# A change to a kernel

A Trainium2 kernel in raw Bass. Each change is traced through the code before it is run; then its result is given, and at the end why.

## The inputs

From the reference program:

~~~python
kernel_name = 'mk_adaln_ffn_d2_seqx_r8_ae1ce8'
~~~

The reference program's inputs, by name, type and shape:

~~~text
x: float32 [64, 32, 512]
cond_128: float32 [64, 128]
fside_S_0: float32 [32]
L0_cond_W0: float32 [128, 128]
L0_cond_b0: float32 [128]
L0_cond_W1: float32 [128, 128]
L0_cond_b1: float32 [128]
L0_cond_W2: float32 [128, 8]
L0_cond_b2: float32 [8]
L0_cond_weight: float32 [8, 32, 32, 1]
L0_cond_bias_k: float32 [8, 32]
L0_ffn_gate_q: int32 [1376, 512]
L0_ffn_gate_scale: float32 [1376]
L0_ffn_gate_A: float32 [512, 32]
L0_ffn_gate_B: float32 [32, 1376]
L0_ffn_up_q: int32 [1376, 512]
L0_ffn_up_scale: float32 [1376]
L0_ffn_up_A: float32 [512, 32]
L0_ffn_up_B: float32 [32, 1376]
L0_ffn_down_q: int32 [512, 1376]
L0_ffn_down_scale: float32 [512]
L0_ffn_down_A: float32 [1376, 32]
L0_ffn_down_B: float32 [32, 512]
L1_cond_weight: float32 [32, 8, 9]
L1_cond_c_weight: float32 [32, 128]
L1_ffn_weight: float32 [512, 512]
~~~

## The kernel

This version passes the check below. Parts that the changes do not touch are left out, as marked.

~~~python
from contextlib import ExitStack
from concourse import mybir
F32 = mybir.dt.float32
F32R = mybir.dt.float32r
BF16 = mybir.dt.bfloat16
I32 = mybir.dt.int32
ACT = mybir.ActivationFunctionType
ALU = mybir.AluOpType
AX_X = mybir.AxisListType.X
AX_XY = mybir.AxisListType.XY
P = 128
B, S, H = 64, 32, 512
TOKENS = B * S
I = 1376
R = 32
EXPERTS = 8
TAPS, PAD = 9, 4
CONV_GROUPS = 4
Q_ZERO, Q_STEP, LR_SCALE = 7.5, 0.005, 0.02
FP8_MAX, AMAX_MIN = 448.0, 1e-12
HC = H // P
HALF = H // 2
IC = -(-I // P)
GROUPS = TOKENS // P
GB = P // S
TILE = 512
TILES = TOKENS // TILE
TG = TILE // P
PHASES = 16
PLACES = H // PHASES
EDGE = 2 * PAD
CG = S // CONV_GROUPS
PAIRS = CONV_GROUPS // 2
STEPS = ((4, 6, 6),) + ((8, 8),) * (TILES - 2) + ((8, 6, 2),)
RING = 8
BUFS = 3
WARM = (4, 2, 1, 6, 2)
LRC = R * I // P
MIX_BANK, BIAS_BANK = 5, 4
FIRST_BANK = (6, 3, 7, MIX_BANK)
EARLY = 6
XT = 12
CONV_BANKS = 4
LATE = GROUPS - TG
ACCUMULATED = (0, 1, 2, 3)
FUSED = (4, 5, 6, 8, 9, 12, 13)
LEAD = (4,)
BEHIND_STEP = {0: (5,), 1: (6,), 3: (8,), 4: (9,), 5: (12,), 6: (13,)}
BY_ACT = (1, 3, 4, 5, 7, 8)
ACT_BUFS = 3
BIAS_ON_PE = (14, 15)
BIAS_BY_POOL = (5, 7, 9, 11)
POOL_LAG = 3
X_MAX = GROUPS
X_REST, X_LAST, W_MAX, W_ALL = X_MAX + 1, X_MAX + 2, X_MAX + 3, X_MAX + 3 + H // P + 1
LAST_BANKS = (3, 5)
LAST_COLUMNS = TILE // 2
W_SPREAD = 5
W_EACH = 3
W_STEPS = 4
ROUND_SCALE, ROUND_MIN = 2.0 ** 20, 1.5 * 2.0 ** 14
COND_WIDTHS = (B, P, P, EXPERTS, 1, 1, EXPERTS, 1, 1)
PARTS = 4
STACKED = PARTS * EXPERTS
SPARE = 1856
COND_AT = tuple(sum(COND_WIDTHS[:n]) for n in range(len(COND_WIDTHS)))
COND_COLS = sum(COND_WIDTHS)
OB = P // S
def width(ic):
    return min(P, I - ic * P)
def build(nc, x, cond_pack, cond_w, cond_w_rest, bias_k, gate_q, up_q, gate_s, up_s,
          lr_a, lr_b, down_q, down_s, down_a, down_b, conv_w, ctx_w, fside, ffn_w,
          batch_mask, ident_in, turned, edges, ffn_turned, bias_row, lr_b_rows, out):
    with ExitStack() as ctx:
        def sb(name, shape, dt, stack=ctx):
            return stack.enter_context(nc.sbuf_tensor(name, shape, dt))
        def sem(name):
            return ctx.enter_context(nc.semaphore(name))
        ps = ctx.enter_context(nc.psum_tensor("ps", [P, 8, 512], F32))
# ... lines 80 to 88 left out
        y_buf = sb("y_buf", [P, 2, H], F32)
# ... lines 90 to 99 left out
        mix = sb("mix", [P, GROUPS, P], F32)
        a_buf = sb("a_buf", [P, 2, TILE], F32)
        b_buf = sb("b_buf", [P, 2, TILE], F32)
        gate_sc = sb("gate_sc", [P, IC], F32)
# ... lines 104 to 110 left out
        up_w = sb("up_w", [P, HC * I], F32R, phase1)
        h_hi = sb("h_hi", [P, IC, TILE], F32R, phase1)
        h_lo = sb("h_lo", [P, IC, TILE], F32R, phase1)
        phase1.close()
        early = ExitStack()
# ... lines 116 to 158 left out
        phase2.close()
        def plain(ap):
            return ap.bitcast(F32)
        def slot_buffers(ap, count):
            parts = CONV_GROUPS + PAIRS
            return [ap[:, n * parts * P:(n + 1) * parts * P].rearrange("p (s q) -> p s q", q=P) for n in range(count)]
        xt = slot_buffers(xt_own[:], 3)
        for wide in (x1_hi, x1_lo):
            xt += slot_buffers(plain(wide[:]).rearrange("p c t -> p (c t)"), 2)
        xt += slot_buffers(plain(lr_b4[:]).rearrange("p m n -> p (m n)"), 3)
        for pair in (a_buf, b_buf):
            xt += slot_buffers(pair[:].rearrange("p m n -> p (m n)"), 1)
        scaled = [pair[:].rearrange("p m n -> p (m n)") for pair in (a_buf, b_buf)] + [xt_own[:, 0:2 * H]]
        above = y_buf[:].rearrange("p m n -> p (m n)").bitcast(BF16).rearrange("p (n q) -> p n q", n=2)
        above = [above[:, 0], above[:, 1], xt_own[:, 2 * H:3 * H].bitcast(BF16)]
# ... lines 174 to 210 left out
        aggb_mm, aggb_ready = sem("aggb_mm"), sem("aggb_ready")
        row_mm, row_ready, row_stored, row_in = sem("row_mm"), sem("row_ready"), sem("row_stored"), sem("row_in")
        ctx_mm, ctx_sum, ctx_full = sem("ctx_mm"), sem("ctx_sum"), sem("ctx_full")
        ctx_hi, ctx_ready = sem("ctx_hi"), sem("ctx_ready")
# ... lines 215 to 227 left out
        silu_ready, h_ready = sem("silu_ready"), sem("h_ready")
        h_hi_ready, h_lo_ready = sem("h_hi_ready"), sem("h_lo_ready")
        down_mm = sem("down_mm")
        sum_ready, s4_hi_ready = sem("sum_ready"), sem("s4_hi_ready")
# ... lines 232 to 234 left out
        yq_ready, y_ready = sem("yq_ready"), sem("y_ready")
# ... lines 236 to 256 left out
        def slot_width(n):
            kind, ic = slots[n]
            return H if kind == "down" else HC * width(ic)
        def slot(n):
            return x_nat[:, GROUPS - RING + n % RING, 0:slot_width(n)].bitcast(I32)
        def slot_values(n):
            return slot(n).rearrange("p (m n) -> p m n", m=2) if slots[n][0] == "down" else slot(n)
        def slot_dram(n):
            kind, ic = slots[n]
            a = {"gate": gate_q, "up": up_q, "down": down_q}[kind]
            return a[:, H * ic:H * ic + slot_width(n)]
        def slot_weights(n):
            kind, ic = slots[n]
            if kind == "down":
                return down_w[:, ic, :, 0:HALF]
            w = {"gate": gate_w[:], "up": up_w[:]}[kind]
            return w[:, H * ic:H * ic + slot_width(n)]
        def bank(ic, n):
            return 4 * (ic % 2) + n
        split_buf = [a_buf[:, 1, :], b_buf[:, 1, :], a_buf[:, 0, :], b_buf[:, 0, :]]
        p_swap, p_sum = a_buf[:, 1, :], b_buf[:, 1, :]
        high_rows, low_rows = (slice(0, 64), slice(64, P)), (slice(64, P), slice(0, 64))
        t4 = [h_hi[:, IC - 1, :], h_lo[:, IC - 1, :]]
        steps = [(t, sum(STEPS[t][:n]), k) for t in range(TILES) for n, k in enumerate(STEPS[t])]
        last_step = [max(n for n, step in enumerate(steps) if step[0] == t) for t in range(TILES)]
        def flat(ap):
            return ap.rearrange("p f q -> p (f q)")
        def fused(g):
            return g in FUSED
        def accumulated(g):
            return g in ACCUMULATED
        def moved_by_act(g):
            return fused(g) or accumulated(g)
        def evicted_before(g, by_act):
            return sum(moved_by_act(e) == by_act for e in range(g))
        def wait_evicted(engine, g):
            if moved_by_act(g):
                engine.wait_ge(o_act, evicted_before(g + 1, True))
            else:
                engine.wait_ge(o_dve, evicted_before(g + 1, False))
        conv_bias = mix_kept
        def counted(n, slots_of):
            return sum(e in slots_of for e in range(n + 1))
        bias_by_dve = [n for n in range(GROUPS) if n not in BIAS_ON_PE + BIAS_BY_POOL]
        def wait_moved(engine, n):
            if n in BIAS_ON_PE:
                engine.wait_ge(z_act, counted(n, BIAS_ON_PE))
            elif n in BIAS_BY_POOL:
                engine.wait_ge(z_raw, counted(n, BIAS_BY_POOL))
            else:
                engine.wait_ge(z_dve, counted(n, bias_by_dve))
        def wait_complete(engine, n):
            if n in BIAS_BY_POOL:
                engine.wait_ge(z_pool, counted(n, BIAS_BY_POOL))
            else:
                wait_moved(engine, n)
        def slot_bias(n):
            bias = conv_bias[:, n * S:(n + 1) * S].rearrange("p (c o) -> p c o", o=CG)
            return bias.unsqueeze(1).to_broadcast([P, PHASES, CONV_GROUPS, CG])
        def slot_columns(buf, n):
            t, j = divmod(n, GB)
            return buf[:, t, :, j * S:(j + 1) * S]
        def conv_bank(n):
            return ps[:, n % CONV_BANKS, :].rearrange("p (c f o) -> p f c o", c=CONV_GROUPS, f=PHASES)
        def last_half(r):
            return ps[:, LAST_BANKS[r], r * LAST_COLUMNS:(r + 1) * LAST_COLUMNS]
        def conv_columns(n):
            return slot_columns(t_t, n).rearrange("p f (c o) -> p f c o", c=CONV_GROUPS)
        def halves(s, n):
            return s[:, n % 2, :].rearrange("p (v c r) -> p v c r", v=2, c=2)
        def part_rows(p, m, v):
            return p[(2 * m + v) * R:(2 * m + v + 1) * R]
        def out_rows(g):
            return out[g * P:(g + 1) * P, :]
        def x_tile(dram, t):
            return dram[t * TILE:(t + 1) * TILE, :].rearrange("(g p) h -> p g h", p=P)
        def mix_cells(src, q, b, g0, g1):
            cells = src[q * S:(q + 1) * S, :].rearrange("p (o g b) -> p b g o", g=GROUPS, b=GB)[:, b, g0:g1]
            blocks = mix[b * S:(b + 1) * S, g0:g1, b * S:(b + 1) * S].rearrange("p g (o q) -> p q g o", q=OB)[:, q]
            return blocks, cells
        row_sb = y_buf[0:B, 0, P:P + S]
        def store(engine, g, done):
            t, gi = divmod(g, TG)
            rows = x_nat[:, g, :].rearrange("p (k n) -> p k n", n=PLACES)
            engine.dma_start(turned[t].rearrange("p (k g n) -> p k g n", g=TG, n=PLACES)[:, :, gi, :],
                             rows).then_inc(done, 16)
            edge = edges[t].rearrange("p (k g n) -> p k g n", g=TG, n=PLACES)[:, :, gi, :]
            for at, into, of in ((0, 1, 0), (PAD, 0, 1)):
                engine.dma_start(edge[:, at:at + PAD, into:into + PLACES - 1],
                                 rows[:, at:at + PAD, of:of + PLACES - 1]).then_inc(done, 16)
        block = ctx.enter_context(nc.Block())
        @block.sync
        def _(sp):
# ... lines 350 to 356 left out
            def load_slot(n):
                if n >= RING:
                    sp.wait_ge(q_ready, n - RING + 1)
                sp.dma_start(slot(n), slot_dram(n)).then_inc(q_in[n % RING], 16)
# ... lines 361 to 372 left out
            sp.dma_start(lr_b_rows.rearrange("m v r (c n) -> (r c) m v n", n=LRC),
                         plain(lr_b_parts[:])).then_inc(lrb_stored, 16)
            sp.wait_ge(lrb_stored, 16)
            for half in range(2):
                sp.dma_start(plain(lr_b4[half * 2 * R:(half + 1) * 2 * R]),
                             lr_b_rows.rearrange("m v r n -> (v r) m n")).then_inc(lrb_laid, 16)
            sp.dma_start(down_sb[:], down_s).then_inc(down_in, 16)
# ... lines 380 to 395 left out
            def load(n):
# ... lines 397 to 403 left out
                if n == 10:
                    sp.wait_ge(h_lo_ready, TILES * IC)
                if n >= LATE:
                    sp.wait_ge(stored_late, 3 * 16 * TG)
# ... lines 408 to 425 left out
            def load_ffn(half):
                for q in range(TG):
                    sp.dma_start(ffn_rows[half][q * PLACES:(q + 1) * PLACES],
                                 ffn_turned.rearrange("(f n) h -> n f h", n=PLACES)[
                                     :, half * PHASES // 2:(half + 1) * PHASES // 2, :]).then_inc(ffn_laid, 16)
# ... lines 431 to 445 left out
        def _(pe):
            mm = nc.tensor.matmul
            def keep_clock(n):
                for _ in range(n):
                    mm(ps[:, 7, :], warm_ones[:, 0:P], warm_ones[:], start=True, stop=True)
# ... lines 451 to 476 left out
            def condition(t):
                pe.wait_ge(x_in[t], 16)
                for c in range(HC):
                    to = FIRST_BANK[c] if t == 0 else c
                    if to == MIX_BANK:
                        pe.wait_ge(mix_saved, 1)
                    for g in range(t * TG, (t + 1) * TG):
                        last = mm(ps[:, to, (g % TG) * P:(g % TG + 1) * P], x_nat[:, g, c * P:(c + 1) * P],
                                  mix[:, g, :], start=True, stop=True)
                    last.then_inc(cond_mm, 1)
            def down_turn(t, j):
                n = t * TG + j
                pe.wait_ge(s4_ready, n + 1)
                pe.wait_ge(yq_ready, n + 1)
                mm(ps[:, 5 + 2 * (j % 2), 0:P], s4[:, n % 2, :], ident_r[:], start=True, stop=True).then_inc(turn_mm, 1)
            def down_low_rank(t, j):
                n = t * TG + j
                pe.wait_ge(t4d_ready, n + 1)
                mm(ps[:, 4 + 2 * (j % 2), :], t4d[:, j * P:(j + 1) * P], down_b4[:],
                   start=True, stop=True).then_inc(down_l_mm, 1)
            def mixed_between(t, j):
                return j == TG - 1 and t + 1 < TILES
            def spread_bias():
                pe.wait_ge(ctx_ready, 2)
                pe.wait_ge(u_ready, TILES * IC)
                mm(ps[:, 3, :], ctx_pick[:], ctx_rhs[:].rearrange("p n o -> p (n o)"),
                   start=True, stop=True).then_inc(bias_mm, 1)
            def down(t, j):
# ... lines 505 to 510 left out
                for ic in range(IC):
                    k = width(ic)
                    if t == TILES - 1 and j == 0 and ic == 5:
                        spread_bias()
                    if j == 0:
                        pe.wait_ge(h_lo_ready, t * IC + ic + 1)
                        if t == 0:
                            pe.wait_ge(q_ready, 2 * IC + ic + 1)
                    if j > 0 and ic == (0 if mixed_between(t, j) else 4):
                        down_turn(t, j - 1)
                    if j > 0 and ic == 8:
                        down_low_rank(t, j - 1)
                    for part in (h_hi, h_lo):
                        first, end = ic == 0 and part is h_hi, ic == IC - 1 and part is h_lo
                        for m in range(2):
                            last = mm(ps[:, 4 + 2 * (j % 2) + m, 0:HALF + R], part[0:k, ic, j * P:(j + 1) * P],
                                      down_w[0:k, ic, m, :], start=first, stop=end)
                last.then_inc(down_mm, 1)
            def low_rank_a(c, part):
                return mm(ps[:, bank(0, 1), :], lr_a_w[:, c].rearrange("p m v r -> p (m v r)"), part[:, c, :],
                          start=c == 0 and part is x1_hi, stop=c == HC - 1 and part is x1_lo)
            def quantised_part(t, ic, m, c, part):
                if t == 0 and c == 0 and part is x1_hi:
                    pe.wait_ge(q_ready, 2 * ic + m + 1)
                w = (gate_w, up_w)[m]
                k = width(ic)
                last = mm(ps[0:k, bank(ic, 2 * m), :], w[:, H * ic + c * k:H * ic + (c + 1) * k], part[:, c, :],
                          start=c == 0 and part is x1_hi, stop=c == HC - 1 and part is x1_lo)
                if c == HC - 1 and part is x1_lo:
                    last.then_inc(q_mm, 1)
            def quantised_chunk(t, ic, m, c):
                quantised_part(t, ic, m, c, x1_hi)
                quantised_part(t, ic, m, c, x1_lo)
            def quantised(t, ic, m):
                for c in range(HC):
                    quantised_chunk(t, ic, m, c)
            def low_rank(t, ic, m):
                mm(ps[0:width(ic), bank(ic, 2 * m + 1), :], lr_b4[:, m, ic * P:ic * P + width(ic)], t4[m],
                   start=True, stop=True).then_inc(l_mm, 1)
            def spread(col, to, mm_sem):
                mm(to, amax[:, col:col + 1].to_broadcast([P, P]), ident[:], start=True, stop=True).then_inc(mm_sem, 1)
# ... lines 552 to 594 left out
            def context():
                pe.wait_ge(ctx_in, 3 * 16)
                for m in range(2):
                    last = mm(ps[m * B:(m + 1) * B, 3, 0:S], cond_sb, stage_ctx_w[:], start=True, stop=True)
                last.then_inc(ctx_mm, 1)
# ... lines 600 to 677 left out
            def keep_clock_late(n):
                for _ in range(n):
                    mm(ps[:, 7, :], t16[:, 0, 0, :], flat(t16[:, 0, 0:TG, :]), start=True, stop=True)
# ... lines 681 to 688 left out
            def add_input(g):
                if g >= 8:
                    wait_evicted(pe, g - 8)
                mm(ps[:, g % 8, :], diag[:], x_nat[:, g, :], start=True, stop=False).then_inc(add_mm, 1)
# ... lines 693 to 718 left out
        def _(act):
            copy, activation = ACT.Copy, nc.scalar.activation
            def load_table(n, func):
                activation(stat[:, 3 + n:4 + n], ones[0:B, 0:1], func)
# ... lines 723 to 740 left out
            def split_high(t, c):
                act.wait_ge(xs_ready, t * HC + c + 1)
                activation(x1_hi[:, c, :], split_buf[c], copy).then_inc(x1_hi_ready, 1)
            def split_mixed(t):
                for c in range(HC):
                    split_high(t, c)
            def swap_parts(t):
                act.wait_ge(p_mm, t + 1)
                for m in range(2):
                    for v in range(2):
                        last = activation(part_rows(p_swap, m, v), part_rows(ps[:, bank(0, 1), :], m, 1 - v), copy,
                                          scale=LR_SCALE)
                    last.then_inc(p_swapped, 1)
# ... lines 754 to 764 left out
            def spread_rest(q):
                act.wait_ge(mix_saved, 1)
                for b in range(GB):
                    activation(*mix_cells(mix_kept[:], q, b, TG, GROUPS), copy).then_inc(mix_rest, 1)
            def down_weights_high():
                act.wait_ge(down_in, 3 * 16)
                activation(down_w[:, :, 0, HALF:], stage_down_a[:], copy).then_inc(down_hi, 1)
                activation(down_b4[:], stage_down_b[:], copy).then_inc(down_hi, 1)
                activation(ident_r[:], ident[:], copy)
            def repeated_high(t):
                for m, rows in enumerate(high_rows):
                    act.wait_ge(p_sum_ready, 2 * t + m + 1)
                    activation(t4[m][rows], p_sum[rows], copy).then_inc(t4_hi_ready, 1)
            def convolution_high():
                act.wait_ge(conv_in, 16)
                act.wait_ge(ctx_in, 3 * 16)
                activation(ctx_pick[:], stage_mask[:, GROUPS:], copy).then_inc(ctx_ready, 1)
                act.wait_ge(ctx_full, 1)
                activation(ctx_rhs[:].rearrange("p n o -> p (n o)"), y_buf[:, 1, :], copy).then_inc(ctx_hi, 1)
            def sum_high(t, j):
                n = t * TG + j
                act.wait_ge(sum_ready, n + 1)
                if n >= 2:
                    act.wait_ge(turn_mm, n - 1)
                activation(halves(s4, n)[:, 0], s_sum[:, n % 2, :].unsqueeze(1).to_broadcast([P, 2, R]), copy,
                           scale=LR_SCALE).then_inc(s4_hi_ready, 1)
            def keep_turned(t, j):
                n = t * TG + j
                act.wait_ge(turn_mm, n + 1)
                activation(t4d[:, j * P:(j + 1) * P], ps[:, 5 + 2 * (j % 2), 0:P], copy).then_inc(t4d_ready, 1)
            def h_high(t, ic):
                n = t * IC + ic
                act.wait_ge(h_ready, n + 1)
                k = width(ic)
                activation(h_hi[0:k, ic, :], a_buf[0:k, ic % 2, :], copy).then_inc(h_hi_ready, 1)
            def magnitude(n):
                wait_complete(act, n)
                if n == 0:
                    act.wait_ge(down_mm, GROUPS)
                activation(slot_columns(t16, n), slot_columns(t_t, n), ACT.Abs).then_inc(v_ready, 1)
            def conv_evict(n):
                act.wait_ge(conv_mm, n + 1)
                act.wait_ge(amax_ready, n + 1)
                activation(conv_columns(n), conv_bank(n), copy).then_inc(z_act, 1)
            def conv_evict_raw(n):
                act.wait_ge(conv_mm, n + 1)
                activation(conv_columns(n), conv_bank(n), copy).then_inc(z_raw, 1)
            def conv_evict_last():
                n = GROUPS - 1
                for r in range(PAIRS):
                    act.wait_ge(conv_half, r + 1)
                    act.wait_ge(amax_ready, n + r + 1)
                    last = activation(conv_columns(n)[:, :, 2 * r:2 * r + 2, :],
                                      last_half(r).rearrange("p (c f o) -> p f c o", c=2, f=PHASES), copy)
                last.then_inc(z_act, 1)
            def unit_diagonal():
                act.wait_ge(w_steps, 6)
                activation(diag[:], ident[:], copy, scale=w_unit_inv).then_inc(diag_unit, 1)
            for t in range(TILES):
                if t > 0:
                    sum_high(t - 1, TG - 1)
                    swap_parts(t)
                    keep_turned(t - 1, TG - 1)
                else:
                    act.wait_ge(scale_ready, 2)
                for ic in range(IC):
                    n = t * IC + ic
                    k = width(ic)
                    act.wait_ge(q_mm, 2 * n + 1)
                    if ic >= 2:
                        act.wait_ge(h_lo_ready, n - 1)
                    activation(a_buf[0:k, ic % 2, :], ps[0:k, bank(ic, 0), :], copy,
                               scale=gate_sc[0:k, ic:ic + 1]).then_inc(ag_ready, 1)
                    if ic == 0:
                        repeated_high(t)
                    act.wait_ge(q_mm, 2 * n + 2)
                    if ic == 1:
                        act.wait_ge(t4_lo_ready, 2 * t + 2)
                    activation(b_buf[0:k, ic % 2, :], ps[0:k, bank(ic, 2), :], copy,
                               scale=up_sc[0:k, ic:ic + 1]).then_inc(au_ready, 1)
                    if t == 0 and ic == 2:
                        down_weights_high()
                    if ic >= 1:
                        h_high(t, ic - 1)
                    if ic == 3 and t == 0:
                        convolution_high()
                    act.wait_ge(g_ready, n + 1)
                    activation(a_buf[0:k, ic % 2, :], a_buf[0:k, ic % 2, :], ACT.Silu).then_inc(silu_ready, 1)
                    if t == 0 and 4 <= ic < 4 + OB:
                        spread_rest(ic - 4)
                    if t == TILES - 1 and W_SPREAD <= ic < W_SPREAD + HC:
                        c = ic - W_SPREAD
                        if c == 0:
                            act.wait_ge(w_steps, 6)
                        else:
                            act.wait_ge(wq_step, (c - 1) * W_STEPS + 1)
                        activation(w_abs16, ffn_f[:, c * H:(c + 1) * H], ACT.Abs,
                                   scale=w_round).then_inc(w_abs, 1)
                h_high(t, IC - 1)
                if t == TILES - 1:
                    act.wait_ge(mix_rest, OB * GB)
                    act.wait_ge(bias_mm, 1)
                    activation(conv_bias[:], ps[:, 3, :], copy).then_inc(bias_kept, 1)
                for j in range(TG - 1):
                    sum_high(t, j)
                    if j == 2 and t < TILES - 1:
                        split_mixed(t + 1)
                    keep_turned(t, j)
                    if t == TILES - 1 and j > 0:
                        act.wait_ge(x2_ready, LATE + j)
                        store(act, LATE + j - 1, stored_late)
            sum_high(TILES - 1, TG - 1)
            keep_turned(TILES - 1, TG - 1)
            act.wait_ge(x2_ready, GROUPS - 1)
            store(act, GROUPS - 2, stored_late)
            act.wait_ge(x2_last, 1)
            store(act, GROUPS - 1, stored_late)
            for n in range(GROUPS - 2):
                if n in BIAS_BY_POOL:
                    conv_evict_raw(n)
                if n == POOL_LAG:
                    unit_diagonal()
                if n >= POOL_LAG:
                    magnitude(n - POOL_LAG)
            for n in range(GROUPS - 2 - POOL_LAG, GROUPS - 3):
                magnitude(n)
            conv_evict(GROUPS - 2)
            magnitude(GROUPS - 3)
            conv_evict_last()
            magnitude(GROUPS - 2)
            def scale_step(n):
                t, f0, k = steps[n]
                a = BY_ACT.index(n)
                if a == 0:
                    act.wait_ge(x_scale_ready, 2)
                act.wait_ge(v_ready, (t + 1) * TG)
                if a >= ACT_BUFS:
                    act.wait_ge(q_fp8_ready, BY_ACT[a - ACT_BUFS] + 1)
                activation(above[a % ACT_BUFS][:, 0:k * P], flat(t16[:, t, f0:f0 + k, :]), ACT.Relu, bias=minus_min,
                           scale=x_round).then_inc(above_ready, 1)
                activation(scaled[a % ACT_BUFS][:, 0:k * P], flat(t_t[:, t, f0:f0 + k, :]), copy,
                           scale=x_scale).then_inc(scaled_ready, 1)
            scale_step(1)
            magnitude(GROUPS - 1)
            act.wait_ge(x_steps, 1)
            activation(out_scale, x_max, copy, scale=w_unit).then_inc(out_scale_ready, 1)
            act.wait_ge(out_scale_ready, 1)
            for n in (3, 4, 5):
                scale_step(n)
            for g in range(GROUPS):
                if g == TG:
                    scale_step(7)
                if g == 2 * TG:
                    scale_step(8)
                if moved_by_act(g):
                    if accumulated(g):
                        act.wait_ge(x2_out, len(ACCUMULATED) * 16)
                    act.wait_ge(ffn_mm, TG * last_step[g // TG] + g % TG + 1)
                    activation(x_nat[:, g, :], ps[:, g % 8, :], copy, scale=out_scale).then_inc(o_act, 1)
            wait_evicted(act, LATE + 1)
            act.dma_start(out_rows(LATE + 1), x_nat[:, LATE + 1, :]).then_inc(out_done, 16)
        @block.gpsimd
        def _(pool):
            nc.gpsimd.memset(att[:, 0:PARTS // 2, :], 0.0).then_inc(att_zero, 1)
            nc.gpsimd.memset(mix[:], 0.0).then_inc(mix_zero, 1)
            nc.gpsimd.memset(zeros[:], 0.0).then_inc(zero_set, 1)
            pool.wait_ge(lrb_hi, 1)
            nc.gpsimd.tensor_tensor(lr_b_parts[:, :, 1, :], stage_lr_b[:], plain(lr_b_parts[:, :, 0, :]),
                                    ALU.subtract).then_inc(lrb_ready, 1)
            pool.wait_ge(row_ready, 1)
            nc.gpsimd.dma_start(bias_row, row_sb).then_inc(row_stored, 16)
            for t in range(TILES):
                for ic in range(IC):
                    n = t * IC + ic
                    k = width(ic)
                    pool.wait_ge(h_hi_ready, n + 1)
                    nc.gpsimd.tensor_tensor(h_lo[0:k, ic, :], a_buf[0:k, ic % 2, :], plain(h_hi[0:k, ic, :]),
                                            ALU.subtract).then_inc(h_lo_ready, 1)
                    if n == 4:
                        pool.wait_ge(row_stored, 16)
                        nc.gpsimd.dma_start(agg_b[:, TILE:],
                                            bias_row.rearrange("b o -> (b o)")[TILE:].partition_broadcast(P)
                                            ).then_inc(row_in, 16)
                for j in range(TG if t + 1 < TILES else TG - 1):
                    n = t * TG + j
                    pool.wait_ge(y_ready, n + 1)
                    nc.gpsimd.tensor_tensor(x_nat[:, n, :], y_buf[:, j % 2, :], x_nat[:, n, :],
                                            ALU.add).then_inc(x2_ready, 1)
            pool.wait_ge(bias_kept, 1)
            for n in BIAS_BY_POOL:
                pool.wait_ge(z_raw, counted(n, BIAS_BY_POOL))
                nc.gpsimd.tensor_tensor(conv_columns(n), conv_columns(n), slot_bias(n), ALU.add).then_inc(z_pool, 1)
            pool.wait_ge(diag_unit, 1)
            pool.wait_ge(x_steps, 2)
            nc.gpsimd.tensor_scalar(diag[:], diag[:], x_inv, None, ALU.mult).then_inc(diag_ready, 1)
            pool.wait_ge(x2_out, len(ACCUMULATED) * 16)
            for g in ACCUMULATED:
                wait_evicted(pool, g)
                nc.gpsimd.dma_start(out_rows(g), x_nat[:, g, :], accum_op=ALU.add).then_inc(out_added, 16)
        @block.vector
        def _(dve):
            v = nc.vector
            v.memset(ones[:], 1.0).then_inc(const_set, 1)
            v.memset(minus_min, -ROUND_MIN)
            for floor in (X_MAX, W_ALL - 1):
                v.memset(amax[:, floor:floor + 1], AMAX_MIN).then_inc(floor_set, 1)
            v.memset(warm_ones[:], 1.0).then_inc(const_set, 1)
            dve.wait_ge(mixw_in, 2 * 16)
            v.tensor_copy(cond_w_hi[:], cond_w_sb[:]).then_inc(mixw_hi, 1)
            dve.wait_ge(cond_in, 16)
            dve.wait_ge(mixw_hi, 1)
            v.scalar_tensor_tensor(cond_w_parts[:].rearrange("k o p -> k (o p)"), plain(cond_w_hi[:]), w_sign,
                                   cond_w_left[:], ALU.mult, ALU.add).then_inc(mixw_ready, 1)
            dve.wait_ge(logit_mm, 1)
            v.tensor_tensor(logits[:], ps[0:B, 2, 0:EXPERTS], b2_sb, ALU.add).then_inc(soft, 1)
            dve.wait_ge(soft, 1)
            v.tensor_reduce(stat[:, 0:1], logits[:], AX_X, ALU.max, negate=True).then_inc(soft, 1)
            dve.wait_ge(exp_done, 1)
            v.reciprocal(stat[:, 2:3], stat[:, 1:2]).then_inc(soft, 1)
            dve.wait_ge(soft, 3)
            v.tensor_scalar(att[:, PARTS // 2:, :], probs[:].unsqueeze(1).to_broadcast([B, PARTS, EXPERTS]),
                            stat[:, 2:3], None, ALU.mult).then_inc(soft, 1)
            dve.wait_ge(att_tr, 2)
            dve.wait_ge(att_hi_ready, 1)
            v.scalar_tensor_tensor(att_parts[:], plain(att_hi[:]), att_sign, ps[0:STACKED, 2, 0:B], ALU.mult,
                                   ALU.add).then_inc(att_parts_ready, 1)
            v.tensor_copy(att_t[:], ps[0:EXPERTS, 3, 0:B]).then_inc(att_ready, 1)
            dve.wait_ge(att_ready, 1)
            dve.wait_ge(bias_k_in, 16)
            first = TILE // S
            v.tensor_tensor(att_bias[:], att_t[:, 0:first].unsqueeze(2).to_broadcast([EXPERTS, first, S]),
                            bias_k_sb[:].unsqueeze(1).to_broadcast([EXPERTS, first, S]),
                            ALU.mult).then_inc(att_ready, 1)
            dve.wait_ge(mix_mm, 1)
            dve.wait_ge(mix_zero, 1)
            for q in range(2):
                for b in range(GB):
                    last = v.tensor_copy(*mix_cells(ps[:, MIX_BANK, :], q, b, 0, TG))
            last.then_inc(mix_ready, 1)
            def convert(n):
                dve.wait_ge(q_in[n % RING], 16 * (n // RING + 1))
                v.tensor_scalar(slot_weights(n), slot_values(n), Q_ZERO, None, ALU.subtract).then_inc(q_ready, 1)
            def split_mixed(t):
                for c in range(HC):
                    dve.wait_ge(cond_mm, t * HC + c + 1)
                    v.tensor_tensor(split_buf[c], ps[:, FIRST_BANK[c] if t == 0 else c, :], agg_b[:, t * TILE:(t + 1) * TILE],
                                    ALU.add).then_inc(xs_ready, 1)
                    if c == 0 and t == 0:
                        convert(2)
                    if c > 0:
                        split_low(t, c - 1)
                split_low(t, HC - 1)
            def split_low(t, c):
                dve.wait_ge(x1_hi_ready, t * HC + c + 1)
                v.tensor_tensor(x1_lo[:, c, :], split_buf[c], plain(x1_hi[:, c, :]),
                                ALU.subtract).then_inc(x1_lo_ready, 1)
            def add_parts(t):
                for m, rows in enumerate(high_rows):
                    dve.wait_ge(p_swapped, 2 * t + m + 1)
                    v.scalar_tensor_tensor(p_sum[rows], ps[rows, bank(0, 1), :], LR_SCALE, p_swap[rows], ALU.mult,
                                           ALU.add).then_inc(p_sum_ready, 1)
            convert(0)
            convert(1)
            dve.wait_ge(lra_hi, 1)
            v.tensor_tensor(lr_a_w[:, :, :, 1, :], stage_lr_a[:], plain(lr_a_w[:, :, :, 0, :]),
                            ALU.subtract).then_inc(lra_ready, 1)
            dve.wait_ge(aggb_ready, 1)
            split_mixed(0)
            convert(3)
            dve.wait_ge(row_mm, 1)
            v.tensor_copy(row_sb, ps[0:B, FIRST_BANK[0], 0:S]).then_inc(row_ready, 1)
            for n in range(4, EARLY):
                convert(n)
            dve.wait_ge(scale_in, 2 * 16)
            v.tensor_scalar(gate_sc[:], gate_sc[:], Q_STEP, None, ALU.mult).then_inc(scale_ready, 1)
            v.tensor_scalar(up_sc[:], up_sc[:], Q_STEP, None, ALU.mult).then_inc(scale_ready, 1)
            add_parts(0)
            def context_sum():
                dve.wait_ge(ctx_in, 3 * 16)
                dve.wait_ge(ctx_mm, 1)
                v.tensor_tensor(y_buf[:, 0, 0:S], ps[:, 3, 0:S], stage_side[:], ALU.add).then_inc(ctx_sum, 1)
            def context_full():
                dve.wait_ge(ctx_sum, 1)
                v.tensor_tensor(y_buf[:, 1, :].rearrange("p (n o) -> p n o", o=S),
                                y_buf[:, 0, 0:S].unsqueeze(1).to_broadcast([P, GROUPS, S]),
                                stage_mask[:, 0:GROUPS].unsqueeze(2).to_broadcast([P, GROUPS, S]),
                                ALU.mult).then_inc(ctx_full, 1)
            def down_a_low():
                dve.wait_ge(down_hi, 1)
                v.tensor_tensor(down_w[:, :, 1, HALF:], stage_down_a[:], plain(down_w[:, :, 0, HALF:]), ALU.subtract)
                dve.wait_ge(down_in, 3 * 16)
                v.tensor_scalar(down_sb[:], down_sb[:], Q_STEP, None, ALU.mult)
            def down_b_low():
                dve.wait_ge(down_hi, 2)
                for q in (1, 3):
                    rows = slice(q * S, (q + 1) * S)
                    last = v.tensor_tensor(down_b4[rows, :], stage_down_b[rows, :], plain(down_b4[rows, :]),
                                           ALU.subtract)
                last.then_inc(down_ready, 1)
            def convolution_low():
                dve.wait_ge(ctx_hi, 1)
                low = ctx_rhs[B:P].rearrange("p n o -> p (n o)")
                v.tensor_tensor(low, y_buf[B:P, 1, :], plain(low), ALU.subtract).then_inc(ctx_ready, 1)
            def down_scaled(t, j):
                n = t * TG + j
                x = 4 + 2 * (j % 2)
                dve.wait_ge(down_mm, n + 1)
                v.tensor_reduce(s_sum[:, n % 2, :], ps[:, x:x + 2, HALF:HALF + R].rearrange("p m r -> p r m"), AX_X,
                                ALU.add).then_inc(sum_ready, 1)
                if n >= 2:
                    dve.wait_ge(x2_ready, n - 1)
                v.tensor_tensor(y_buf[:, j % 2, :].rearrange("p (m n) -> p m n", m=2), ps[:, x:x + 2, 0:HALF],
                                down_sb[:].rearrange("p (m n) -> p m n", m=2), ALU.mult).then_inc(yq_ready, 1)
            def sum_low(t, j):
                n = t * TG + j
                dve.wait_ge(s4_hi_ready, n + 1)
                v.scalar_tensor_tensor(halves(s4, n)[:, 1], s_sum[:, n % 2, :].unsqueeze(1).to_broadcast([P, 2, R]),
                                       LR_SCALE, plain(halves(s4, n)[:, 0]), ALU.mult, ALU.subtract).then_inc(s4_ready, 1)
            def down_sum(t, j):
                n = t * TG + j
                dve.wait_ge(down_l_mm, n + 1)
                dve.wait_ge(yq_ready, n + 1)
                v.tensor_tensor(y_buf[:, j % 2, :], ps[:, 4 + 2 * (j % 2), :], y_buf[:, j % 2, :],
                                ALU.add).then_inc(y_ready, 1)
            def largest_of(row_mm, rows, at, largest, steps_done):
                dve.wait_ge(row_mm, rows)
                v.tensor_reduce(largest, ps[:, at, 0:rows * P], AX_X, ALU.max).then_inc(steps_done, 1)
            def inverse_of(largest, inverse, steps_done):
                dve.wait_ge(steps_done, 1)
                v.reciprocal(inverse, largest).then_inc(steps_done, 1)
                dve.wait_ge(steps_done, 2)
            def weight_max(c):
                dve.wait_ge(ffn_in, 16)
                v.tensor_reduce(amax[:, W_MAX + c:W_MAX + c + 1], ffn_f[:, c * H:(c + 1) * H], AX_X, ALU.max,
                                apply_absolute_value=True).then_inc(wmax_part, 1)
            def weight_largest():
                dve.wait_ge(wmax_part, HC)
                dve.wait_ge(floor_set, 2)
                v.tensor_reduce(amax[:, W_ALL:W_ALL + 1], amax[:, W_MAX:W_ALL], AX_X, ALU.max).then_inc(wmax, 1)
            def weight_scale():
                inverse_of(w_max, w_inv, w_steps)
                v.tensor_scalar(w_scale, w_inv, FP8_MAX, None, ALU.mult).then_inc(w_steps, 1)
                v.tensor_scalar(w_round, w_inv, FP8_MAX, ROUND_SCALE, ALU.mult,
                                ALU.mult).then_inc(w_steps, 1)
                v.tensor_scalar(w_unit, w_max, 1.0 / FP8_MAX, -1.0 / FP8_MAX, ALU.mult,
                                ALU.mult).then_inc(w_steps, 1)
                v.tensor_scalar(w_unit_inv, w_inv, FP8_MAX, -FP8_MAX, ALU.mult,
                                ALU.mult).then_inc(w_steps, 1)
                dve.wait_ge(w_steps, 6)
            def round_weight(n):
                c = n // W_STEPS
                w = ffn_f[:, c * H:(c + 1) * H]
                if n > 0:
                    dve.wait_ge(wq_step, n)
                if n % W_STEPS == 0:
                    dve.wait_ge(w_abs, c + 1)
                    v.tensor_scalar(w_m16, w_abs16, ROUND_MIN, None, ALU.max).then_inc(wq_step, 1)
                elif n % W_STEPS == 1:
                    v.scalar_tensor_tensor(w_plus, w, w_scale, w_m16, ALU.mult, ALU.add).then_inc(wq_step, 1)
                elif n % W_STEPS == 2:
                    v.tensor_tensor(w_m16, w_plus, w_m16, ALU.subtract).then_inc(wq_step, 1)
                else:
                    v.tensor_scalar(ffn_q[:, c * H:(c + 1) * H], w_m16, FP8_MAX, -FP8_MAX, ALU.min,
                                    ALU.max).then_inc(wq_step, 1)
            def add_bias(n):
                if n == 0:
                    dve.wait_ge(bias_kept, 1)
                    dve.wait_ge(q_mm, 2 * TILES * IC)
                dve.wait_ge(conv_mm, n + 1)
                v.tensor_tensor(conv_columns(n), conv_bank(n), slot_bias(n), ALU.add).then_inc(z_dve, 1)
            def largest_in_slot(n):
                if n in BIAS_ON_PE:
                    dve.wait_ge(conv_mm, n + 1)
                    v.tensor_reduce(amax[:, n:n + 1], ps[:, n % CONV_BANKS, :], AX_X, ALU.max,
                                    apply_absolute_value=True).then_inc(amax_ready, 1)
                else:
                    wait_complete(dve, n)
                    v.tensor_reduce(amax[:, n:n + 1], slot_columns(t_t, n), AX_XY, ALU.max,
                                    apply_absolute_value=True).then_inc(amax_ready, 1)
            def convert_in_chunk(ic):
                done = [EARLY + 2 * n + max(0, n - IC // 2 - 1) for n in (ic, ic + 1)]
                for n in range(*done):
                    convert(n)
            for t in range(TILES):
                if t > 0:
                    add_parts(t)
                for m, rows in enumerate(high_rows):
                    dve.wait_ge(t4_hi_ready, 2 * t + m + 1)
                    v.tensor_tensor(t4[m][low_rows[m]], p_sum[rows], plain(t4[m][rows]),
                                    ALU.subtract).then_inc(t4_lo_ready, 1)
                    if m == 0:
                        if t > 0:
                            down_sum(t - 1, TG - 1)
                        else:
                            context_sum()
                for ic in range(IC):
                    n = t * IC + ic
                    k = width(ic)
                    a, b = a_buf[0:k, ic % 2, :], b_buf[0:k, ic % 2, :]
                    if t == 0 and ic == 2:
                        context_full()
                    if t == 0 and ic == 3:
                        down_a_low()
                    if t == 0 and ic == 4:
                        down_b_low()
                    if t == 0 and ic == 5:
                        convolution_low()
                    dve.wait_ge(ag_ready, n + 1)
                    dve.wait_ge(l_mm, 2 * n + 1)
                    v.tensor_tensor(a, ps[0:k, bank(ic, 1), :], a, ALU.add).then_inc(g_ready, 1)
                    dve.wait_ge(au_ready, n + 1)
                    dve.wait_ge(l_mm, 2 * n + 2)
                    v.tensor_tensor(b, ps[0:k, bank(ic, 3), :], b, ALU.add).then_inc(u_ready, 1)
                    if t == 0 and ic < IC - 1:
                        convert_in_chunk(ic)
                    if t == TILES - 1 and ic == W_SPREAD - 1:
                        largest_of(w_row_mm, 1, bank(W_SPREAD, 1), w_max, w_steps)
                    dve.wait_ge(silu_ready, n + 1)
                    dve.wait_ge(u_ready, n + 1)
                    v.tensor_tensor(a, a, b, ALU.mult).then_inc(h_ready, 1)
                    if t == 0 and ic == IC - 1:
                        convert_in_chunk(ic)
                    if t == TILES - 1:
                        if ic in (1, 2):
                            weight_max(2 * ic - 2)
                            weight_max(2 * ic - 1)
                        if ic == 3:
                            weight_largest()
                        if ic == W_SPREAD - 1:
                            weight_scale()
                        if ic >= W_SPREAD:
                            first = W_EACH * (ic - W_SPREAD)
                            for n in range(first, min(first + W_EACH, W_STEPS * HC)):
                                round_weight(n)
                for j in range(TG):
                    down_scaled(t, j)
                    sum_low(t, j)
                    if j == 0 and t == 0:
                        dve.wait_ge(row_in, 16)
                    if j == 2 and t + 1 < TILES:
                        split_mixed(t + 1)
                    if j < TG - 1:
                        down_sum(t, j)
            down_sum(TILES - 1, TG - 1)
            n = GROUPS - 1
            dve.wait_ge(y_ready, n + 1)
            v.tensor_tensor(x_nat[:, n, :], y_buf[:, n % 2, :], x_nat[:, n, :], ALU.add).then_inc(x2_last, 1)
            for n in range(GROUPS):
                if n in bias_by_dve:
                    add_bias(n)
                if n - POOL_LAG in BIAS_BY_POOL:
                    largest_in_slot(n - POOL_LAG)
                if n > 0 and n - 1 not in BIAS_BY_POOL:
                    largest_in_slot(n - 1)
            def largest_in_half(r, col):
                dve.wait_ge(conv_half, r + 1)
                v.tensor_reduce(amax[:, col:col + 1], last_half(r), AX_X, ALU.max,
                                apply_absolute_value=True).then_inc(amax_ready, 1)
            largest_in_half(0, GROUPS - 1)
            dve.wait_ge(amax_ready, GROUPS)
            v.tensor_reduce(amax[:, X_REST:X_REST + 1], amax[:, 0:X_REST], AX_X, ALU.max).then_inc(x_rest, 1)
            largest_in_half(1, X_LAST)
            largest_of(x_row_mm, 2, 6, x_max, x_steps)
            inverse_of(x_max, x_inv, x_steps)
            v.tensor_scalar(x_round, x_inv, FP8_MAX, ROUND_SCALE, ALU.mult,
                            ALU.mult).then_inc(x_scale_ready, 1)
            v.tensor_scalar(x_scale, x_inv, FP8_MAX, None, ALU.mult).then_inc(x_scale_ready, 1)
            def round_from(n, t, f0, k):
                if n == 0:
                    dve.wait_ge(x_scale_ready, 1)
                if f0 == 0:
                    dve.wait_ge(v_ready, (t + 1) * TG)
                if n >= 2:
                    dve.wait_ge(q_fp8_ready, n - 1)
                v.tensor_scalar(m16[:, n % 2, 0:k * P], flat(t16[:, t, f0:f0 + k, :]), x_round, ROUND_MIN,
                                ALU.mult, ALU.max).then_inc(m_ready, 1)
            def add_round(n, t, f0, k):
                if n in BY_ACT:
                    a = BY_ACT.index(n)
                    dve.wait_ge(above_ready, a + 1)
                    dve.wait_ge(scaled_ready, a + 1)
                    v.scalar_tensor_tensor(v_plus[:, n % 2, 0:k * P], above[a % ACT_BUFS][:, 0:k * P], ROUND_MIN,
                                           scaled[a % ACT_BUFS][:, 0:k * P], ALU.add, ALU.add).then_inc(
                                               v_plus_ready, 1)
                    return
                if n == 0:
                    dve.wait_ge(x_scale_ready, 2)
                dve.wait_ge(m_ready, sum(e not in BY_ACT for e in range(n + 1)))
                v.scalar_tensor_tensor(v_plus[:, n % 2, 0:k * P], flat(t_t[:, t, f0:f0 + k, :]), x_scale,
                                       m16[:, n % 2, 0:k * P], ALU.mult, ALU.add).then_inc(v_plus_ready, 1)
            def subtract(n, t, f0, k):
                dve.wait_ge(v_plus_ready, n + 1)
                if n >= BUFS:
                    dve.wait_ge(ffn_mm, TG * (n - BUFS + 1))
                q, v_sum = q_fp8[:, n % BUFS, 0:k * P], v_plus[:, n % 2, 0:k * P]
                if n in BY_ACT:
                    v.scalar_tensor_tensor(q, above[BY_ACT.index(n) % ACT_BUFS][:, 0:k * P], ROUND_MIN, v_sum,
                                           ALU.add, ALU.subtract).then_inc(q_fp8_ready, 1)
                else:
                    v.tensor_tensor(q, m16[:, n % 2, 0:k * P], v_sum, ALU.subtract).then_inc(q_fp8_ready, 1)
            def output(t):
                for g in range(t * TG, (t + 1) * TG):
                    if not moved_by_act(g):
                        dve.wait_ge(out_scale_ready, 1)
                        dve.wait_ge(ffn_mm, TG * last_step[t] + g % TG + 1)
                        v.scalar_tensor_tensor(x_nat[:, g, :], ps[:, g % 8, :], out_scale, x_nat[:, g, :],
                                               ALU.mult, ALU.add).then_inc(o_dve, 1)
            round_from(0, *steps[0])
            for n, step in enumerate(steps):
                add_round(n, *step)
                if n + 1 < len(steps) and n + 1 not in BY_ACT:
                    round_from(n + 1, *steps[n + 1])
                for t in range(TILES - 2):
                    if n == last_step[t] + 2:
                        output(t)
                subtract(n, *step)
                if n == len(steps) - 2:
                    output(TILES - 2)
            output(TILES - 1)
def kernel(x, cond_128, fside_S_0, L0_cond_W0, L0_cond_b0, L0_cond_W1, L0_cond_b1, L0_cond_W2, L0_cond_b2,
           L0_cond_weight, L0_cond_bias_k, L0_ffn_gate_q, L0_ffn_gate_scale, L0_ffn_gate_A, L0_ffn_gate_B,
           L0_ffn_up_q, L0_ffn_up_scale, L0_ffn_up_A, L0_ffn_up_B, L0_ffn_down_q, L0_ffn_down_scale,
           L0_ffn_down_A, L0_ffn_down_B, L1_cond_weight, L1_cond_c_weight, L1_ffn_weight):
    import numpy as np
    import concourse.bacc as bacc
    from concourse.bass_utils import run_bass_kernel_spmd
    a = np.asarray
    into_order = list(range(PHASES - PAD, PHASES)) + list(range(PHASES - PAD))
    of_order = list(range(PAD)) + list(range(PHASES - PAD, PHASES)) + list(range(PAD, PHASES - PAD))
    places = np.arange(H).reshape(PLACES, PHASES)
    order, t_order = places[:, into_order].T.reshape(-1), places[:, of_order].T.reshape(-1)
    def chunked(w):
        w = a(w).T[order].reshape(HC, P, I)
        return np.concatenate([w[:, :, ic * P:ic * P + width(ic)].transpose(1, 0, 2).reshape(P, -1)
                               for ic in range(IC)], axis=1)
    def by_chunk(w):
        w = a(w)
        w = np.concatenate([w, np.zeros((IC * P - I,) + w.shape[1:], w.dtype)])
        return w.reshape(IC, P, -1).transpose(1, 0, 2).reshape(P, -1)
    def broadcast(w, n):
        return np.broadcast_to(a(w)[None, :], (n, len(w)))
    def in_parts(values):
        return np.repeat(np.array(values, np.float32), EXPERTS)[:, None]
    cond_w = a(L0_cond_weight).reshape(EXPERTS, S * S)
    lr_a = np.stack([a(L0_ffn_gate_A)[order], a(L0_ffn_up_A)[order]], axis=1).reshape(HC, P, 2 * R).transpose(1, 0, 2)
    cond_pack = np.zeros((P, COND_COLS), np.float32)
    for at, w in zip(COND_AT, (a(cond_128).T, a(L0_cond_W0), a(L0_cond_W1), a(L0_cond_W2), a(L0_cond_b0)[:, None],
                               a(L0_cond_b1)[:, None], broadcast(L0_cond_b2, B), in_parts((1, -1, 1, -1)),
                               in_parts((1, 1, -1, -1)))):
        cond_pack[:w.shape[0], at:at + w.shape[1]] = w
    w = a(L1_cond_weight)
    conv_w = np.zeros((CG, PHASES, CONV_GROUPS, PHASES, CG), w.dtype)
    edge_w = np.zeros((2, CG, EDGE, PAIRS, 2, EDGE, CG), w.dtype)
    for m in range(CONV_GROUPS):
# ... lines 1319 to 1330 left out
    arrays = {
# ... lines 1332 to 1339 left out
        "down_a": by_chunk(L0_ffn_down_A), "down_b": np.tile(a(L0_ffn_down_B)[:, order], (4, 1)),
# ... lines 1341 to 1347 left out
    aps = [nc.dram_tensor(k, v.shape, mybir.dt.from_np(v.dtype), kind="ExternalInput").ap()
           for k, v in arrays.items()]
    out = nc.dram_tensor("out", (TOKENS, H), F32, kind="ExternalOutput").ap()
    turned = nc.dram_tensor("turned", (TILES, P, TG * H), F32, kind="Internal").ap()
    edges = nc.dram_tensor("edges", (TILES, P, TG * EDGE * PLACES), F32, kind="Internal").ap()
    ffn_turned = nc.dram_tensor("ffn_turned", (H, H), mybir.dt.bfloat16, kind="Internal").ap()
    bias_row = nc.dram_tensor("bias_row", (B, S), F32, kind="Internal").ap()
    lr_b_rows = nc.dram_tensor("lr_b_rows", (2, 2, R, I), F32, kind="Internal").ap()
# ... lines 1356 to 1361 left out
~~~

## The check

Each version is built for the chip and then run in the instruction-level simulator with its race detector on. The run must end, and the outputs must be finite and agree with the reference within bounds. A version can fail by a data race, a semaphore race, a deadlock, NaN or inf, wrong values, a read of memory that it has not written, or a refusal by the build. The simulator fills memory that was never written with NaN and refuses most reads of bytes that still belong to an earlier tile.

## Change 1, to the kernel above

~~~diff
--- before.py
+++ after.py
@@ -937,10 +937,11 @@
                 for ic in range(IC):
                     n = t * IC + ic
                     k = width(ic)
-                    pool.wait_ge(h_hi_ready, n + 1)
-                    nc.gpsimd.tensor_tensor(h_lo[0:k, ic, :], a_buf[0:k, ic % 2, :], plain(h_hi[0:k, ic, :]),
-                                            ALU.subtract).then_inc(h_lo_ready, 1)
-                    if n == 4:
+                    if t > 0:
+                        pool.wait_ge(h_hi_ready, n + 1)
+                        nc.gpsimd.tensor_tensor(h_lo[0:k, ic, :], a_buf[0:k, ic % 2, :], plain(h_hi[0:k, ic, :]),
+                                                ALU.subtract).then_inc(h_lo_ready, 1)
+                    if n == 0:
                         pool.wait_ge(row_stored, 16)
                         nc.gpsimd.dma_start(agg_b[:, TILE:],
                                             bias_row.rearrange("b o -> (b o)")[TILE:].partition_broadcast(P)
@@ -1141,6 +1142,11 @@
                     wait_complete(dve, n)
                     v.tensor_reduce(amax[:, n:n + 1], slot_columns(t_t, n), AX_XY, ALU.max,
                                     apply_absolute_value=True).then_inc(amax_ready, 1)
+            def h_low(ic):
+                k = width(ic)
+                dve.wait_ge(h_hi_ready, ic + 1)
+                v.tensor_tensor(h_lo[0:k, ic, :], a_buf[0:k, ic % 2, :], plain(h_hi[0:k, ic, :]),
+                                ALU.subtract).then_inc(h_lo_ready, 1)
             def convert_in_chunk(ic):
                 done = [EARLY + 2 * n + max(0, n - IC // 2 - 1) for n in (ic, ic + 1)]
                 for n in range(*done):
@@ -1175,6 +1181,8 @@
                     dve.wait_ge(au_ready, n + 1)
                     dve.wait_ge(l_mm, 2 * n + 2)
                     v.tensor_tensor(b, ps[0:k, bank(ic, 3), :], b, ALU.add).then_inc(u_ready, 1)
+                    if t == 0 and ic > 0:
+                        h_low(ic - 1)
                     if t == 0 and ic < IC - 1:
                         convert_in_chunk(ic)
                     if t == TILES - 1 and ic == W_SPREAD - 1:
@@ -1184,6 +1192,7 @@
                     v.tensor_tensor(a, a, b, ALU.mult).then_inc(h_ready, 1)
                     if t == 0 and ic == IC - 1:
                         convert_in_chunk(ic)
+                        h_low(ic)
                     if t == TILES - 1:
                         if ic in (1, 2):
                             weight_max(2 * ic - 2)
~~~

### Trace

1. The diff, hunk by hunk.
   - Pool loop: for t = 0 Pool loses `pool.wait_ge(h_hi_ready, n + 1)` and the subtract into `h_lo` that increments `h_lo_ready`. The bias-row block, which waits `row_stored`, loads `agg_b[:, TILE:]` and increments `row_in`, moves from n == 4 to n == 0.
   - New DVE function `h_low(ic)`: waits `h_hi_ready`, reads `a_buf` and `h_hi`, writes `h_lo`, increments `h_lo_ready`.
   - DVE chunk loop at t = 0: `h_low(ic - 1)` after the `u_ready` add, before `convert_in_chunk`.
   - DVE at t = 0, ic = 10: `h_low(10)` after the last conversions.

2. Counts. I = 1376 gives IC = 11, and the last width is 96. At t = 0 DVE calls `h_low(0)` to `h_low(9)` in trips 1 to 10, then `h_low(10)`. That is 11 increments. Pool gives 11 for each later t, starting at n = 11. The totals the readers expect, such as `pe.wait_ge(h_lo_ready, t * IC + ic + 1)` and `h_lo_ready, TILES * IC`, remain right.

3. Can Pool's increments mix with DVE's on `h_lo_ready`? Pool's first, at n = 11, needs `h_hi_ready` 12, so ACT's `h_high(1, 0)`, so `h_ready` 12 from DVE. DVE makes that multiply after `h_low(10)` on a queue the Trainium skill's PSUM page calls strict FIFO. Also, before it DVE runs `down_scaled(0, 0)`, which waits `down_mm` from a PE that has already waited for `h_lo_ready` 11. Values 1 to 11 are DVE's alone and value 12 follows them, so no wait is ambiguous.

4. Can the new wait close a cycle? Trip 1: DVE does the g and u adds, then waits `h_hi_ready` 1. ACT reaches `h_high(0, 0)` after both copies of trip 1, needing `h_ready` 1 from DVE's trip 0. That is done. Trip 5: ACT's copy waits `h_lo_ready` 4, which is `h_low(3)`, run by DVE in trip 4; then `h_high(0, 4)` needs `h_ready` 5 from trip 4. Done. After the loop, `h_high(0, 10)` needs `h_ready` 11, given just before `h_low(10)` waits.

5. Conversions now come behind `h_low`. At trip ic, `convert_in_chunk(ic)` starts at slot 6 + 2·ic, the gate of chunk ic + 3, so PE's weights for trip ic are already converted. At trip 2 the new wait passes only after ACT's `down_weights_high`, which needs `down_in` 48. At that point `q_ready` is 10, where the earlier order would have reached 12. `load_slot(n)` needs n − 7, so loads through slot 17 can issue. Where two of the three `down_in` loads fall among the slot loads is left out, so a block here cannot be shown.

6. Data of `h_low`. The read of `a_buf[0:k, ic % 2, :]` follows the multiply that made it through `h_ready` and `h_hi_ready`. Overwrite: ACT's copy of trip ic + 2 waits `h_lo_ready` n − 1 = ic + 1, the increment of `h_low(ic)`. For chunk 10, `t4[1]` is `h_lo[:, 10, :]`; DVE had waited `l_mm` 22 in trip 10, so the last low-rank matmul has read it. Both SBUF inputs start at partition 0, so the quadrant caution of the Trainium skill's VectorE page does not arise. The operands mirror Pool's in shape and dtype.

7. Next, the waits that go with the removed Pool block. Before, Pool ran n = 4, then `pool.wait_ge(row_stored, 16)`, then n = 5 to 10, whose `h_lo_ready` increments lay behind that wait. PE's `down(0, 0)` waits `h_lo_ready` 11, so everything behind `down_mm` 1 was also behind the completion of the row store. Does anything else carry that edge now?

8. The row store is `nc.gpsimd.dma_start(bias_row, row_sb).then_inc(row_stored, 16)`, and `row_sb = y_buf[0:B, 0, P:P + S]`: partitions 0 to 63, slot 0, columns 128 to 159. The DMA reads these bytes asynchronously. Writers of slot 0 afterwards: `context_sum` writes columns 0 to 31, disjoint. `context_full` writes slot 1. `down_scaled(0, 0)` writes `y_buf[:, 0, :]`, all 512 columns, covering the DMA's source.

9. Waits before that write: `down_mm` 1; `x2_ready` is skipped since n = 0 is below 2. `down_mm` 1 comes from PE after `h_lo_ready` 11, now entirely DVE's own increments at t = 0. These depend on ACT's `h_hi_ready`, PE's matmuls and DVE itself; none depends on `row_stored`. DVE's only related wait is `dve.wait_ge(row_in, 16)`, placed after `down_scaled(0, 0)` and `sum_low(0, 0)`. It comes too late for the overwrite.

10. Could Pool reach DVE by another semaphore? Pool's earlier increments `att_zero`, `mix_zero`, `zero_set` and `lrb_ready` precede the row store. Its next one is `x2_ready` at n = 0, after `y_ready` 1, itself later than the write in question. `row_stored` is waited on only by Pool among the printed lines. The opening of `down` is left out, but no printed edge orders the store's read with the overwrite. The earlier move to n == 0 does not help: a wait on Pool orders only what later waits on Pool.

11. In time the store starts near the first split and should end long before the first down projection, so values would likely be right. The accesses are nevertheless ordered by no semaphore, which a race detector judging by order reports.

12. The early load of `agg_b[:, TILE:]`: its first reader is `split_mixed(1)`, behind `row_in` 16 at j = 0. Whether those bytes share space with a staging buffer lies in lines left out; no claim rests on it. The DRAM read of `bias_row` is still behind `row_stored`.

13. Weighing: counts, `h_lo_ready`, deadlock order on the printed lines and `h_low`'s data all hold. The lost edge from `row_stored` to `down_scaled(0, 0)` leaves the DMA read of `row_sb` and DVE's write of `y_buf` slot 0 unordered on every schedule. The forecast is a data race on `y_buf`; the remaining doubt is a detector that looks only at overlap in time, or an ordering wait in lines left out.

Verdict before the run: it fails with a data race (chance of passing: 17 in 100).

### Result

The version failed with a data race.

~~~text
RaceCondition: Single-core race (core 0)
WRITE(y_buf) without proper synchronization with prior op READ(y_buf) that updates row_stored to 16, but this WRITE only waited on row_stored >= 0. The prior op is SDMA packets on SWDGE queue 0 (qPoolDynamic) engines 0,1,2,3,4,5,6,7,8,9,10,11,12,13,14,15 (#0 on engine 0).
Prior Instruction I-3477 :  PL DMACopy wait:S[row_ready]>=1 out=[dt.float32@bias_row_set:[[32, 64], [1, 32]]] in=[dt.float32@y_buf_set+128:[[1024, 64], [1, 32]]] queue=qPoolDynamic mode=Copy oob_is_err=True cce_op=AluOpType.bypass single_packet=False ant_dge_precooked=False  update:S[row_stored]+=16
Current Instruction I-3869 : DVE TensorTensor out=[dt.float32@y_buf_set:[[1024, 128], [1, 512]]] in=[dt.float32@ps_set+2048:[[4096, 128], [512, 2], [1, 256]], dt.float32@down_sb_set:[[512, 128], [1, 512]]] op=AluOpType.mult  update:S[yq_ready]++1
~~~

## Trying a fix

Steps 8 and 9 found this fault. I-3477 is Pool's row store, reading `row_sb` at y_buf_set+128; I-3869 is the `yq_ready` multiply of `down_scaled(0, 0)`, overwriting slot 0 with no wait on `row_stored`. The repair must put `row_stored` 16 before that write, on DVE itself.

~~~diff
--- before.py
+++ after.py
@@ -1075,4 +1075,6 @@
                 if n >= 2:
                     dve.wait_ge(x2_ready, n - 1)
+                if n == 0:
+                    dve.wait_ge(row_stored, 16)
                 v.tensor_tensor(y_buf[:, j % 2, :].rearrange("p (m n) -> p m n", m=2), ps[:, x:x + 2, 0:HALF],
                                 down_sb[:].rearrange("p (m n) -> p m n", m=2), ALU.mult).then_inc(yq_ready, 1)
~~~

The store's full 16 increments now precede the first whole-slot write of `y_buf`, and later writes follow it on DVE. The store needs only `row_ready`, given by DVE long before, and Pool's earlier work, so no cycle arises; no count changes. What remains is a hidden second fault, such as space shared with the earlier `agg_b` load. That load and any staging reads likely ran before the reported write without complaint, so a pass is expected. Chance of passing: 88 in 100.

The patched version passed the check.

The pass confirms that waiting for `row_stored` before the multiply cures the fault; the patched version was not run on a chip. The wait holds that multiply, and what follows it on DVE, behind the store; the subtracts of t = 0 stay on DVE and the early `agg_b` load stays. Three phrases go too far: "on DVE itself" asks more than the rule, since an edge that reaches DVE through another engine would serve, as it did before the change; "first whole-slot write of `y_buf`" is true of slot 0, since `context_full` fills slot 1 earlier; "later writes follow it on DVE" omits ACT's `above` writes, behind `x_scale_ready`.

## Why change 1 failed

The deciding rule, from the Trainium skill's DMA page, is that a DMA's end is known by the full count of its completion semaphore. Before the change, Pool's own wait, in front of its later subtracts, carried that completion to DVE through PE.

On a chip nothing orders the pair in the failing version either, so the objection is more than a checker's. Whether a run would be corrupted is not run.

The trace in hindsight. Steps 7 to 10 decided it: the lost `row_stored` edge and the overlapping columns are what the message shows; the late `row_in` wait is read from the code.

Step 5 is false in "At trip ic, `convert_in_chunk(ic)` starts at slot 6 + 2·ic, the gate of chunk ic + 3": the slot number holds to ic = 6. From ic = 7 the extra term counts, giving 21, 24, 27 and 30. The order of kinds in `slots` is left out, so what it says of gates and of PE's weights is likely at most.

Step 6's "ACT's copy of trip ic + 2" holds for chunks 0 to 8 only. For chunks 9 and 10 the next printed writer of `a_buf` is DVE's own `split_mixed(1)`, behind `down_mm` 3 and so behind `h_lo_ready` 11.

Step 10's "Its next one is `x2_ready`" holds only with `row_in`, treated in step 9, set aside.

Steps 10 and 12 touched left-out lines and said so; step 11's timing is an estimate. The result settles the doubt whether a left-out wait orders the pair; as to the detector, its message judges by the wait on `row_stored` and names no overlap in time.

To carry over. When producing instructions move off an engine, list the waits that stood before them on the old queue and check which later accesses, here DVE's overwrite of a DMA's source, were ordered only through their increments.
